# A change to a kernel

A Trainium2 kernel in raw Bass. Each change is traced through the code before it is run; then its result is given, and at the end why.

## The inputs

From the reference program:

~~~python
kernel_name = 'mk_vit_tower_d4_tok_img1024_r4_b042b9'
~~~

The reference program's inputs, by name, type and shape:

~~~text
x: float32 [16, 3, 112, 112]
L0_tok_W1: float32 [768, 256]
L0_tok_b1: float32 [256]
L0_tok_W2: float32 [256, 256]
L0_tok_b2: float32 [256]
L0_attn_Wq: float32 [512, 256]
L0_attn_Wkv_down: float32 [64, 256]
L0_attn_Wk_up: float32 [512, 64]
L0_attn_Wv_up: float32 [512, 64]
L0_attn_Wo: float32 [256, 512]
L0_ffn_Wg: float32 [256, 8]
L0_ffn_Ws1: float32 [256, 512]
L0_ffn_Ws3: float32 [256, 512]
L0_ffn_Ws2: float32 [512, 256]
L0_ffn_We1: float32 [8, 256, 512]
L0_ffn_We3: float32 [8, 256, 512]
L0_ffn_We2: float32 [8, 512, 256]
L1_attn_W1_q: float32 [64, 256]
L1_attn_W2_q: float32 [64, 256]
L1_attn_W1_k: float32 [64, 256]
L1_attn_W2_k: float32 [64, 256]
L1_attn_W_v: float32 [256, 256]
L1_attn_b_v: float32 [256]
L1_attn_W_out: float32 [256, 256]
L1_attn_b_out: float32 [256]
L1_ffn_w1: float32 [1024, 256]
L1_ffn_b1: float32 [1024]
L1_ffn_w2: float32 [256, 1024]
L1_ffn_b2: float32 [256]
L2_attn_Wq: float32 [256, 256]
L2_attn_bq: float32 [256]
L2_attn_Wk: float32 [256, 256]
L2_attn_bk: float32 [256]
L2_attn_Wv: float32 [256, 256]
L2_attn_bv: float32 [256]
L2_attn_Wo: float32 [256, 256]
L2_attn_bo: float32 [256]
L2_attn_conv_w: float32 [16, 16, 3]
L2_attn_conv_b: float32 [16]
L2_ffn_q_proj_w: float32 [128, 256]
L2_ffn_router_w: float32 [48, 128]
L2_ffn_aux_keys: float32 [1024, 128]
L2_ffn_aux_values: float32 [1024, 256]
L2_ffn_reliability_mask: float32 [1024]
L2_ffn_unc_w1: float32 [64, 256]
L2_ffn_unc_b1: float32 [64]
L2_ffn_unc_w2: float32 [1, 64]
L2_ffn_unc_b2: float32 [1]
L2_ffn_gate_w1: float32 []
L2_ffn_gate_bias: float32 []
L3_attn_Wq: float32 [256, 256]
L3_attn_Wk: float32 [256, 256]
L3_attn_Wv: float32 [256, 256]
L3_attn_Wo: float32 [256, 256]
L3_ffn_W_r: float32 [256, 256]
L3_ffn_W_k: float32 [256, 256]
L3_ffn_W_v: float32 [256, 256]
L3_ffn_mu_r: float32 [256]
L3_ffn_mu_k: float32 [256]
~~~

## The kernel

This version passes the check below. Parts that the changes do not touch are left out, as marked.

~~~python
from contextlib import ExitStack
from itertools import zip_longest
import numpy as np
import concourse.bass as bass
from concourse import mybir
ALU = mybir.AluOpType
ACT = mybir.ActivationFunctionType
AX = mybir.AxisListType
F32 = mybir.dt.float32
F16 = mybir.dt.float16
F8 = mybir.dt.float8e4
FR = mybir.dt.float32r
U32 = mybir.dt.uint32
P = 128
IMAGES = 16
TOK = 49
SLOT = 64
PAIR = 2
TILES = IMAGES // PAIR
LANES = 2
STEPS = TILES // LANES
VALID = PAIR * TOK
D = 256
DC = D // P
PATCH = 768
PC = PATCH // P
HEADS = 16
HD = D // HEADS
HPC = P // HD
HPAIRS = HEADS // 2
VW = HD + 1
BIG_HEADS = 8
BIG_HD = 64
BIG_D = BIG_HEADS * BIG_HD
BIG_C = BIG_D // P
BIG_PAIRS = BIG_HEADS // 2
RANK = 64
FF = 512
FFC = FF // P
EXPERTS = 8
BRANCHES = EXPERTS + 1
HALF = IMAGES * TOK // 2
UNITS = FFC * 2
RING = 3
LINES = 6
LC = HEADS * LINES
QFF = 1024
QC = QFF // P
KWIN = 8
KOUT = 6
BLOCKS = 9
KPAD = KOUT * BLOCKS + 2
BLOCKS_A = 5
BOT = 128
RD = 48
RDP = 64
SLOTS = 1024
SC = SLOTS // P
UNC = 64
MASKED = -1e30
EPS = 1e-5
def done(i, lane):
    return i * LANES + (lane + 1)
def tile_of(i, lane):
    return i * LANES + lane
def spread(ap, axis, n):
    out = ap.unsqueeze(axis)
    shape = list(out.shape)
    shape[axis] = n
    return out.broadcast_to(shape)
class Shared:
    def __init__(self, sems, n):
        self.sems, self.base = sems, n * TILES
    def __getitem__(self, name):
        return self.sems[name]
    def done(self, i, lane):
        return i * LANES + (self.base + lane + 1)
class Own:
    def __init__(self, sem):
        self.sem, self.n = sem, 0
class Chain:
    def __init__(self, eng, own, per=0, steps=STEPS):
        self.eng, self.own, self.base, self.per, self.steps = eng, own, own.n, per, steps
        self.i, self.n = 0, own.n
    def enter(self, i):
        self.i, self.n = i, self.base
    def add(self, ins):
        self.n += 1
        ins.then_inc(self.own.sem, 1)
        return self.n
    def wait(self, n):
        self.eng.wait_ge(self.own.sem, self.i * self.per + n if self.per else n)
    def link(self, ins):
        self.wait(self.add(ins))
    def leave(self):
        if not self.per:
            self.own.n = self.n
        elif self.i is not None:
            assert self.n - self.base == self.per, (self.own.sem, self.n - self.base, self.per)
            self.own.n = self.base + self.per * self.steps
def lanes(i):
    return range(LANES) if i is not None else ()
def through(steps):
    for _ in steps:
        pass
def rounds(eng, steps, before):
    through(zip_longest(before, steps(0, None)))
    with eng.Fori(0, STEPS - 1) as i:
        through(steps(i + 1, i))
    return steps(None, STEPS - 1)
def build(nc, a, out, stages=99):
    with ExitStack() as ctx:
        def sb(name, shape, dt=F32):
            return ctx.enter_context(nc.sbuf_tensor(name, shape, dt))
        def sem(name):
            return ctx.enter_context(nc.semaphore(name))
        ps = ctx.enter_context(nc.psum_tensor("ps", [P, 8, 512], F32))
        def bank(lane, k):
            return ps[:, 4 * lane + k, :]
        def banks(lane, k, n):
            return ps[:, 4 * lane + k:4 * lane + k + n, :]
        class Carver:
            def __init__(self, base, size, dt=F32):
                self.base, self.size, self.dt, self.at = base, size, dt, 0
# ... lines 125 to 138 left out
        with nc.sbuf_tensor("experts_lo", [P, RING * expert_words], FR) as experts_lo:
            pass
        experts = sb("experts", [P, RING * expert_words])
        cut = Carver(experts, RING * expert_words)
        expert_up = [cut.take([P, 2, DC, FF]) for _ in range(RING)]
        expert_down = [cut.take([P, FFC, D]) for _ in range(RING)]
        cut = Carver(experts_lo, RING * expert_words, FR)
        up_lo = [cut.take([P, 2, DC, FF], FR) for _ in range(RING)]
        down_lo = [cut.take([P, FFC, D], FR) for _ in range(RING)]
        with nc.sbuf_tensor("up_hi", [P, 2, 2, DC, P], FR) as up_hi:
# ... lines 149 to 151 left out
        LATE = ("memory", "rope", "mix")
        loads = {}
        def load(group, name, view=None, shape=None, dt=F32):
            src = a[name] if view is None else view
            shape = shape or list(src.shape)
            t = late.take(shape, dt) if group in LATE else sb("w_" + name, shape, dt)
            loads.setdefault(group, []).append((t, src))
            return t
        def chunked(name):
            return a[name].rearrange("(c p) n -> p c n", p=P)
        def rows(name, n=P):
            return a[name].unsqueeze(0).broadcast_to([n, a[name].shape[0]])
# ... lines 164 to 224 left out
        def need(eng, group):
            eng.wait_ge(loaded[group], 16 * len(loads[group]))
# ... lines 227 to 250 left out
        with nc.sbuf_tensor("split", [P, split_words], FR) as split:
            pass
        arena = sb("arena", [P, arena_words])
        cut = Carver(padded, 5200)
# ... lines 255 to 265 left out
        def images(ap):
            r = len(ap.shape)
            names = " ".join(f"x{k}" for k in range(r - 1))
            v = ap.rearrange(f"{names} (b s) -> {names} b s", b=PAIR)
            return v[(slice(None),) * r + (slice(0, TOK),)]
        def compact(ap):
            r = len(ap.shape)
            names = " ".join(f"x{k}" for k in range(r - 1))
            return ap.rearrange(f"{names} (b s) -> {names} b s", b=PAIR)
        norm_sems = {k: sem("norm_" + k) for k in ("stats", "veps", "rstd", "xn", "xT_psum", "xT")}
        NORMS = ("big", "experts", "lines", "quant", "conv", "memory", "rope", "mix")
# ... lines 277 to 279 left out
        ATTENTIONS = ("lines", "conv", "rope")
        room_sems = {"room": sem("room")}
        ROOMS = ("big", "lines", "quant", "conv", "memory", "rope", "mix")
        early, late_part = Own(sem("dve_early")), Own(sem("dve_late"))
        own_pool = Own(sem("pool_own"))
        def all_read(dve, room, steps=STEPS):
            dve.wait_ge(room["room"], room.base + LANES * steps + LANES)
        def norm_stats(dve, s, chain, i, src=h, into=None):
            into = meanvar if into is None else into
            for l in range(LANES):
                n = chain.add(nc.vector.bn_stats(stat[:, l], src[:, tile_of(i, l)] if src is h else src[:, l]))
            chain.wait(n)
            nc.vector.memset(spare[:], 0.0)
            for l in range(LANES):
                nc.vector.bn_aggr(into[:, l], stat[:, l]).then_inc(s["stats"], 1)
        def norm_power(pool, s, i, lane):
            pool.wait_ge(s["stats"], s.done(i, lane))
            nc.gpsimd.tensor_tensor(rstd[:, lane, 0:1], meanvar[:, lane, 1:2], eps[:, 0:1],
                                    ALU.add).then_inc(s["veps"], 1)
            pool.wait_ge(s["veps"], s.done(i, lane))
            nc.gpsimd.tensor_tensor(rstd[:, lane, 1:2], rstd[:, lane, 0:1], half_power[:, 0:1],
                                    ALU.pow).then_inc(s["rstd"], 1)
        def norm_apply(dve, s, i, lane):
            dve.wait_ge(s["rstd"], s.done(i, lane))
            nc.vector.tensor_scalar(xn[:, lane], h[:, tile_of(i, lane)], meanvar[:, lane, 0:1],
                                    rstd[:, lane, 1:2], ALU.subtract, ALU.mult).then_inc(s["xn"], 1)
        def norm_turn(pe, s, i, lane):
            pe.wait_ge(s["xn"], s.done(i, lane))
            for c in range(DC):
                mm = pe.transpose(bank(lane, 0)[:, c * P:(c + 1) * P], xn[:, lane, c * P:(c + 1) * P],
                                  ident[:])
            mm.then_inc(s["xT_psum"], 1)
        def norm_keep(act, s, i, lane):
            act.wait_ge(s["xT_psum"], s.done(i, lane))
            nc.scalar.copy(xT[:, lane], bank(lane, 0)[:, 0:D].rearrange("p (c t) -> p c t", c=DC)
                           ).then_inc(s["xT"], 1)
        def norm_keep_twice(act, s, t, i, lane):
            act.wait_ge(s["xT_psum"], s.done(i, lane))
            src = bank(lane, 0)[:, 0:D].rearrange("p (b t) -> p b t", t=SLOT)[:, :, 0:TOK]
            nc.scalar.copy(xD[:, lane].rearrange("p c b j t -> p (c b) j t"), spread(src, 2, 2)
                           ).then_inc(t["xD"], 1)
        def values(pe, s, w, i, lane):
            for b in range(PAIR):
                for c in range(DC):
                    lhs = xD[:, lane, c, b].rearrange("p j t -> p (j t)")
                    mm = pe.matmul(bank(lane, 0)[0:VALID, b * D:(b + 1) * D], lhs, w[:, c],
                                   start=(c == 0), stop=(c == DC - 1))
            mm.then_inc(s["v_psum"], 1)
        def values_keep(act, s, i, before, lane):
            act.wait_ge(s["v_psum"], s.done(i, lane))
            if before is not None:
                act.wait_ge(s["o_psum"], s.done(before, lane))
            v = bank(lane, 0)[0:VALID].rearrange("p (b q j d) -> p b q j d", b=PAIR, j=2, d=HD)
            for j in range(2):
                last = nc.scalar.activation(vbd[:, lane, :, :, j, 0:HD], v[:, :, :, j], ACT.Copy,
                                            scale=vmask[:, j:j + 1])
            last.then_inc(s["v"], 1)
        def softmax_shift(dve, s, chain, sc, probs, i, lane):
            chain.link(nc.vector.tensor_reduce(smax[:, lane], sc, AX.X, ALU.max))
            nc.vector.tensor_tensor(probs, sc, spread(smax[:, lane], 2, TOK),
                                    ALU.subtract).then_inc(s["shifted"], 1)
        def softmax_exp(act, s, probs, scale, i, lane):
            act.wait_ge(s["shifted"], s.done(i, lane))
            nc.scalar.activation(probs, probs, ACT.Exp, scale=scale).then_inc(s["probs"], 1)
        def probs_turn(pe, s, probs, i, lane):
            pe.wait_ge(s["probs"], s.done(i, lane))
            flat = probs.rearrange("p h k -> p (h k)")
            for q in range(HPAIRS):
                mm = pe.transpose(bank(lane, 2 + q // 4)[0:VALID, (q % 4) * P:(q % 4 + 1) * P],
                                  flat[:, q * VALID:(q + 1) * VALID], ident[:])
            mm.then_inc(s["pT_psum"], 1)
        def probs_keep(act, s, pT, i, lane):
            act.wait_ge(s["pT_psum"], s.done(i, lane))
            nc.scalar.copy(pT[:, lane].rearrange("p (g q) t -> p g (q t)", g=2), banks(lane, 2, 2)[0:VALID]
                           ).then_inc(s["pT"], 1)
        def weigh(pe, s, pT, i, lane):
            pe.wait_ge(s["pT"], s.done(i, lane))
            pe.wait_ge(s["v"], s.done(i, lane))
            for b in range(PAIR):
                for q in range(HPAIRS):
                    mm = pe.matmul(bank(lane, 2)[SLOT * b:SLOT * (b + 1), q * 2 * VW:(q + 1) * 2 * VW],
                                   pT[:, lane, q, SLOT * b:SLOT * (b + 1)],
                                   vbd[:, lane, b, q].rearrange("p j d -> p (j d)"),
                                   start=True, stop=True)
            mm.then_inc(s["o_psum"], 1)
        def normalise(dve, s, chain, bias, i, lane):
            dve.wait_ge(s["o_psum"], s.done(i, lane))
            o = bank(lane, 2)[:, 0:HEADS * VW].rearrange("p (h d) -> p h d", h=HEADS)
            chain.link(nc.vector.reciprocal(rden[:, lane], o[:, :, HD]))
            dst = on[:, lane, 0:D].rearrange("p (h d) -> p h d", h=HEADS)
            ins = nc.vector.tensor_tensor(dst, o[:, :, 0:HD], spread(rden[:, lane], 2, HD), ALU.mult)
            if bias is not None:
                chain.link(ins)
                ins = nc.vector.tensor_tensor(on[:, lane, 0:D], on[:, lane, 0:D], bias[:], ALU.add)
            ins.then_inc(s["on"], 1)
        def heads_turn(pe, s, i, lane):
            pe.wait_ge(s["on"], s.done(i, lane))
            for c in range(DC):
                mm = pe.transpose(bank(lane, 3)[:, c * P:(c + 1) * P], on[:, lane, c * P:(c + 1) * P],
                                  ident[:])
            mm.then_inc(s["oT_psum"], 1)
        def heads_keep(act, s, i, lane):
            act.wait_ge(s["oT_psum"], s.done(i, lane))
            nc.scalar.copy(oT[:, lane, 0:DC], bank(lane, 3)[:, 0:D].rearrange("p (c t) -> p c t", c=DC)
                           ).then_inc(s["oT"], 1)
        def project_out(pe, s, w, i, lane):
            pe.wait_ge(s["oT"], s.done(i, lane))
            for c in range(DC):
                mm = pe.matmul(bank(lane, 2)[:, 0:D], oT[:, lane, c], w[:, c],
                               start=(c == 0), stop=(c == DC - 1))
            mm.then_inc(s["y_psum"], 1)
        def residual(dve, s, room, chain, bias, i, lane):
            dve.wait_ge(s["y_psum"], s.done(i, lane))
            n = tile_of(i, lane)
            src = bank(lane, 2)[:, 0:D]
            if bias is not None:
                chain.link(nc.vector.tensor_tensor(y[:, lane], src, bias[:], ALU.add))
                src = y[:, lane]
            nc.vector.tensor_tensor(h[:, n], h[:, n], src, ALU.add).then_inc(room["room"], 1)
        def load_group(sp, g):
            for t, src in loads[g]:
                sp.dma_start(t[:], src).then_inc(loaded[g], 16)
# ... lines 402 to 407 left out
            def sync(sp):
                sp.dma_start(patches[:, 0:2], a["patches"][:, 0:2]).then_inc(patches_in, 16)
                load_group(sp, "tokens")
                sp.dma_start(patches[:, 2:TILES], a["patches"][:, 2:TILES]).then_inc(patches_in, 16)
                for g in ("big", "gate", "lines", "quant", "conv"):
                    if g == "gate":
                        for j in range(RING):
                            sp.dma_start(expert_up[j][:], a["moe_up"][j]).then_inc(weights_in[j], 16)
                            sp.dma_start(expert_down[j][:], a["moe_down"][j]).then_inc(weights_in[j], 16)
                    load_group(sp, g)
# ... lines 418 to 437 left out
            def scalar(act, before):
                need(act, "tokens")
                act.wait_ge(zeroed, 4)
                with act.Fori(0, STEPS) as i:
                    for l in range(LANES):
                        act.wait_ge(u_psum, done(i, l))
                        for m in range(DC):
                            last = nc.scalar.activation(images(hid[:, l, m]),
                                                        compact(bank(l, 0)[:, m * VALID:(m + 1) * VALID]),
                                                        ACT.Silu, bias=b1t[:, m:m + 1])
                        last.then_inc(hid_ready, 1)
            def vector(dve, before):
                need(dve, "tokens")
                with dve.Fori(0, STEPS) as i:
                    for l in range(LANES):
                        dve.wait_ge(y_psum, done(i, l))
                        nc.vector.tensor_tensor(h[:, tile_of(i, l)], bank(l, 1)[:, 0:D], b2t[:],
                                                ALU.add).then_inc(y_room, 1)
                dve.wait_ge(y_room, TILES + LANES)
            def gpsimd(pool):
                nc.gpsimd.memset(rstd[:], 0.0).then_inc(y_room, LANES)
                nc.gpsimd.memset(credit[:], 0.0).then_inc(room_sems["room"], LANES)
            return dict(sync=sync, tensor=tensor, scalar=scalar, vector=vector, gpsimd=gpsimd)
        weights_in = [sem(f"expert_in{j}") for j in range(RING)]
        def big_stage():
# ... lines 463 to 557 left out
            def scalar(act, before):
                need(act, "big")
                def steps(nxt, cur):
                    for l in lanes(nxt):
                        norm_keep(act, s, nxt, l)
                    yield
                    for l in lanes(cur):
# ... lines 565 to 651 left out
            def gpsimd(pool):
                with pool.Fori(0, STEPS) as i:
                    for l in range(LANES):
                        norm_power(pool, s, i, l)
            return dict(tensor=tensor, scalar=scalar, vector=vector, gpsimd=gpsimd)
        def experts_stage():
# ... lines 658 to 689 left out
            def opening(eng, front, before):
                through(zip_longest(before, front(0)))
                with eng.Fori(0, STEPS - 1) as i:
                    through(front(i + 1))
            def sync(sp):
                with sp.Fori(0, BRANCHES // RING - 1) as i:
                    for j in range(RING):
                        sp.wait_ge(e["down"], i * (RING * UNITS) + (j + 1) * UNITS)
                        sp.dma_start(expert_up[j], a["moe_up"][i * RING + (RING + j)]).then_inc(weights_in[j], 16)
                        sp.dma_start(expert_down[j], a["moe_down"][i * RING + (RING + j)]).then_inc(weights_in[j], 16)
                sp.wait_ge(e["down"], BRANCHES * UNITS)
                for g in LATE:
                    load_group(sp, g)
            def tensor(pe, before):
                need(pe, "gate")
                def front(i):
                    yield
                    for l in range(LANES):
                        norm_turn(pe, s, i, l)
                    yield
                    yield
                    for l in range(LANES):
                        pe.wait_ge(s["xT"], s.done(i, l))
                        for c in range(DC):
                            mm = pe.matmul(bank(l, 1)[:, 0:EXPERTS], xT[:, l, c], wg[:, c],
                                           start=(c == 0), stop=(c == DC - 1))
                        mm.then_inc(e["logit_psum"], 1)
# ... lines 717 to 737 left out
                def down(i, unit, j):
                    f, half = unit // 2, unit % 2
                    if half == 0:
                        pe.wait_ge(e["down_split"], i * (RING * FFC) + (j * FFC + f + 1))
                    pe.wait_ge(e["hidden"], i * (RING * UNITS) + (j * UNITS + unit + 1))
                    for m in range(DC):
                        w_hi, w_lo = down_hi[:, f % 2, m * P:(m + 1) * P], down_lo[j][:, f, m * P:(m + 1) * P]
                        for w, x in ((w_hi, hidden_hi), (w_hi, hidden_lo), (w_lo, hidden_hi)):
                            mm = pe.matmul(ps[:, 2 * m + half, 0:HALF], w, x[:, unit % 2], start=False, stop=False)
                    mm.then_inc(e["down"], 1)
# ... lines 748 to 779 left out
            def scalar(act, before):
                need(act, "gate")
                def front(i):
                    for l in range(LANES):
                        act.wait_ge(s["xT_psum"], s.done(i, l))
                        nc.scalar.copy(compact(x_hi[:, :, tile_of(i, l)]),
                                       images(bank(l, 0)[:, 0:D].rearrange("p (c t) -> p c t", c=DC))
                                       ).then_inc(e["x_hi"], 1)
                        norm_keep(act, s, i, l)
                    yield
                opening(act, front, before)
# ... lines 791 to 920 left out
        def small_buffers():
            cut = Carver(arena, arena_words)
            v = {
                "scores": cut.take([P, LANES, HEADS, KPAD]),
                "probs": cut.take([P, LANES, HEADS, TOK]),
                "pT": cut.take([VALID, LANES, HPAIRS, P]),
                "kbd": cut.take([P, LANES, DC * PAIR * HPC * KPAD]),
                "qkT": cut.take([P, LANES, 2 * DC, P]),
            }
            v["qT"] = v["qkT"][:, :, 0:DC]
            v["kT"] = v["qkT"][:, :, DC:]
            return v, cut
        def lines_stage():
# ... lines 934 to 945 left out
            def kbd(lane):
                return v["kbd"][0:LC, lane, 0:PAIR * HEADS * TOK].rearrange(
                    "p (b h k) -> p b h k", b=PAIR, h=HEADS)
# ... lines 949 to 997 left out
            def scalar(act, before):
                need(act, "lines")
                def steps(nxt, cur):
                    for l in lanes(nxt):
                        norm_keep_twice(act, s, t, nxt, l)
                        norm_keep(act, s, nxt, l)
                    for l in lanes(nxt):
                        act.wait_ge(e["qk_psum"], done(nxt, l))
# ... lines 1006 to 1027 left out
            def block_keys(eng, e, i, l, b, name):
                eng.wait_ge(e["kT"], done(i, l))
                keys = v["kT"][0:LC, l, 0, SLOT * b:SLOT * b + TOK]
                (nc.vector if name == "kbd_lo" else nc.gpsimd).tensor_tensor(
                    kbd(l)[:, b], spread(keys, 1, HEADS), spread(line_mask[:], 2, TOK),
                    ALU.mult).then_inc(e[name], 1)
# ... lines 1034 to 1108 left out
        def quant_stage():
# ... lines 1110 to 1116 left out
            QH = QC // 2
# ... lines 1118 to 1146 left out
            def scalar(act, before):
                need(act, "quant")
                def steps(nxt, cur):
                    for l in lanes(cur):
                        act.wait_ge(e["up_lo"], done(cur, l))
                        nc.scalar.copy(spare_act[:, l:l + 1], half_power[:, 0:1])
                        for m in range(QH):
                            last = nc.scalar.activation(images(hq[:, l, m]),
                                                        compact(bank(l, 1)[:, m * VALID:(m + 1) * VALID]),
                                                        ACT.Relu, bias=qb1[:, m:m + 1], saturate=False)
                        last.then_inc(e["h_lo"], 1)
                    yield
                    for l in lanes(nxt):
                        norm_keep(act, s, nxt, l)
                return rounds(act, steps, before)
            def vector(dve, before):
# ... lines 1163 to 1197 left out
            def gpsimd(pool):
                with pool.Fori(0, STEPS) as i:
                    for l in range(LANES):
                        norm_power(pool, s, i, l)
            return dict(tensor=tensor, scalar=scalar, vector=vector, gpsimd=gpsimd)
        def conv_stage():
# ... lines 1204 to 1213 left out
            def kbd(lane, c):
                n = PAIR * HPC * KPAD
                return v["kbd"][:, lane, c * n:(c + 1) * n].rearrange("p (b k h) -> p b k h", b=PAIR, h=HPC)
# ... lines 1217 to 1235 left out
                    yield
                    for l in lanes(nxt):
                        pe.wait_ge(s["xT"], s.done(nxt, l))
                        for side, w in ((1, cwk), (0, cwq)):
                            for m in range(DC):
                                for c in range(DC):
                                    mm = pe.matmul(compact(bank(l, 1)[:, (2 * side + m) * VALID:(2 * side + m + 1) * VALID]),
                                                   w[:, c, m * P:(m + 1) * P], images(xT[:, l, c]),
                                                   start=(c == 0), stop=(c == DC - 1))
                        mm.then_inc(e["qk_psum"], 1)
                    for l in lanes(nxt):
                        pe.wait_ge(t["xD"], t.done(nxt, l))
                        values(pe, t, cwv, nxt, l)
                    yield
                    for l in lanes(cur):
                        probs_turn(pe, t, probs[:, l], cur, l)
                    for l in lanes(cur):
                        weigh(pe, t, pT, cur, l)
                    for l in lanes(cur):
                        heads_turn(pe, t, cur, l)
                    yield
                    for l in lanes(nxt):
                        pe.wait_ge(e["kbd_lo"], done(nxt, l))
                        pe.wait_ge(e["kbd_hi"], done(nxt, l))
                        pe.wait_ge(e["qT"], done(nxt, l))
                        pe.wait_ge(t["v"], t.done(nxt, l))
                        for b in range(PAIR):
                            for c in range(DC):
                                for j in range(BLOCKS):
                                    lhs = kbd(l, c)[:, b, j * KOUT:j * KOUT + KWIN].rearrange("p k h -> p (k h)")
                                    mm = pe.matmul(bank(l, b)[c * SLOT:(c + 1) * SLOT, j * TOK:(j + 1) * TOK],
                                                   lhs, v["qT"][:, l, c, SLOT * b:SLOT * b + TOK],
                                                   start=True, stop=True)
                        mm.then_inc(e["raw_psum"], 1)
                    yield
                    for l in lanes(cur):
                        project_out(pe, t, cwo, cur, l)
                return rounds(pe, steps, before)
            def scalar(act, before):
                need(act, "conv")
                def steps(nxt, cur):
                    for l in lanes(nxt):
                        norm_keep_twice(act, s, t, nxt, l)
                        norm_keep(act, s, nxt, l)
                    yield
                    for l in lanes(cur):
                        softmax_exp(act, t, probs[:, l], 1.0, cur, l)
                    for l in lanes(cur):
                        probs_keep(act, t, pT, cur, l)
                    yield
                    for l in lanes(nxt):
                        values_keep(act, t, nxt, cur, l)
                    yield
                    for l in lanes(cur):
                        heads_keep(act, t, cur, l)
                    yield
                    for l in lanes(nxt):
                        act.wait_ge(e["clear"], 2)
                        act.wait_ge(e["raw_psum"], done(nxt, l))
                        for b in range(PAIR):
                            last = nc.scalar.copy(raw[:, l, b, :, 0:TOK],
                                                  bank(l, b)[:, 0:BLOCKS * TOK].rearrange("p (j q) -> p j q", j=BLOCKS))
                        last.then_inc(e["raw"], 1)
                return rounds(act, steps, before)
            def block_keys(eng, i, l, c, name):
                eng.wait_ge(e["kpad"], done(i, l))
                (nc.vector if name == "kbd_lo" else nc.gpsimd).tensor_tensor(
                    kbd(l, c), spread(kpad[:, l, c], 3, HPC), spread(spread(head_mask[:], 1, KPAD), 1, PAIR),
                    ALU.mult).then_inc(e[name], 1)
            def vector(dve, before):
                need(dve, "conv")
                chain = Chain(dve, early)
                for s3 in range(3):
                    n = chain.add(nc.vector.tensor_tensor(mix[:, s3], spread(taps[:, :, s3], 2, KOUT),
                                                          spread(shifts[:, s3], 1, HEADS), ALU.mult))
                chain.wait(n)
                chain.link(nc.vector.tensor_tensor(mix[:, 0], mix[:, 0], mix[:, 1], ALU.add))
                nc.vector.tensor_tensor(mix[:, 0], mix[:, 0], mix[:, 2], ALU.add).then_inc(e["band"], 1)
                chain.leave()
                first, second = Chain(dve, early, per=LANES), Chain(dve, late_part, per=6 * LANES)
                def steps(nxt, cur):
                    first.enter(nxt)
                    second.enter(cur)
                    if nxt is None:
                        all_read(dve, room, steps=STEPS - 1)
                    if nxt is not None:
                        norm_stats(dve, s, first, nxt)
                    for l in lanes(nxt):
                        norm_apply(dve, s, nxt, l)
                    yield
                    for l in lanes(cur):
                        dve.wait_ge(t["scores"], t.done(cur, l))
                        w = HEADS * KOUT
                        for k0, nb, bk in ((0, BLOCKS_A, 0), (BLOCKS_A, BLOCKS - BLOCKS_A, 1)):
                            n = second.add(nc.vector.tensor_tensor(
                                scores[:, l, :, k0 * KOUT:(k0 + nb) * KOUT].rearrange("p o (j k) -> p j o k", k=KOUT),
                                bank(l, 2 + bk)[:, 0:nb * w].rearrange("p (j o k) -> p j o k", o=HEADS, k=KOUT),
                                spread(spread(cbias[:], 2, KOUT), 1, nb), ALU.add))
                        second.wait(n)
                        softmax_shift(dve, t, second, scores[:, l, :, 0:TOK], probs[:, l], cur, l)
                    yield
                    for l in lanes(nxt):
                        dve.wait_ge(e["qk_psum"], done(nxt, l))
                        dve.wait_ge(e["clear"], 2)
                        qk = bank(l, 1)[:, 0:4 * VALID].rearrange("p (m b k) -> p m b k", m=4, b=PAIR)
                        for c in range(DC):
                            last = nc.vector.tensor_scalar(kpad[:, l, c, :, 1:TOK + 1], qk[:, DC + c], cbk[:, c:c + 1],
                                                           None, ALU.add)
                        last.then_inc(e["kpad"], 1)
                        for c in range(DC):
                            last = nc.vector.tensor_scalar(images(v["qT"][:, l, c]), qk[:, c], cbq[:, c:c + 1],
                                                           float(HD) ** -0.5, ALU.add, ALU.mult)
                        last.then_inc(e["qT"], 1)
                    for l in lanes(nxt):
                        block_keys(dve, nxt, l, 0, "kbd_lo")
                    yield
                    for l in lanes(cur):
                        normalise(dve, t, second, cbv, cur, l)
                    yield
                    yield
                    for l in lanes(cur):
                        residual(dve, t, room, second, cbo, cur, l)
                    first.leave()
                    second.leave()
                    if nxt is None:
                        all_read(dve, room)
                return rounds(dve, steps, before)
            def gpsimd(pool):
                need(pool, "conv")
                pool.wait_ge(norm_sems["stats"], (NORMS.index("conv")) * TILES + 1)
                nc.gpsimd.memset(kpad, 0.0).then_inc(e["clear"], 1)
                nc.gpsimd.memset(raw, 0.0).then_inc(e["clear"], 1)
                with pool.Fori(0, STEPS) as i:
                    for l in range(LANES):
                        norm_power(pool, s, i, l)
                    for l in range(LANES):
                        block_keys(pool, i, l, 1, "kbd_hi")
            return dict(tensor=tensor, scalar=scalar, vector=vector, gpsimd=gpsimd)
        def memory_stage():
            cut = Carver(arena, arena_words)
            scores = cut.take([P, LANES, SLOTS])
            rest = cut.take([P, LANES, SLOTS])
            top = cut.take([P, LANES, 8])
            top_exp = cut.take([P, LANES, 8])
            lowest = cut.take([P, LANES])
            total = cut.take([P, LANES])
            learned = cut.take([P, TILES])
            gate = cut.take([P, TILES])
            mean = cut.take([P, 1])
            cut.at = second_words
            doubt = cut.take([P, TILES, UNC])
            qT = cut.take([BOT, LANES, VALID])
            spread_mv = cut.take([P, LANES, 2])
            logvar = cut.take([P, TILES, 1])
            wT = cut.take([P, LANES, SC, P])
            found = cut.take([P, TILES, D])
            s = Shared(norm_sems, NORMS.index("memory"))
            room = Shared(room_sems, ROOMS.index("memory"))
            e = {k: sem("mem_" + k) for k in (
                "rk_psum", "rk", "q_psum", "q", "rq_psum", "rq", "scores", "rest", "exps", "w", "wT_psum",
                "wT_lo", "wT_hi", "found_psum", "found", "doubt", "logvar", "mean", "added", "learned", "trust",
                "unsure", "gate")}
            def flat(ap):
                return ap.rearrange("p t o -> p (t o)")
            def tensor(pe, before):
                need(pe, "memory")
                pe.wait_ge(ones_set, 1)
                def steps(nxt, cur):
                    for l in lanes(cur):
                        pe.wait_ge(e["rq"], done(cur, l))
                        pe.wait_ge(room["room"], room.done(cur, l))
                        for k in range(2):
                            mm = pe.matmul(bank(l, 2 + k), rqT[0:RDP + 1, l], rkT[:, k * 512:(k + 1) * 512],
                                           start=True, stop=True)
                        mm.then_inc(e["scores"], 1)
                    yield
                    if cur is None:
                        for k in range(2):
                            mm = pe.matmul(bank(0, k)[0:RDP], mrw[:], mkt[:, k * 512:(k + 1) * 512], start=True, stop=True)
                        mm.then_inc(e["rk_psum"], 1)
                        pe.wait_ge(e["rk"], 1)
                    for l in lanes(nxt):
                        norm_turn(pe, s, nxt, l)
                    yield
                    yield
                    for l in lanes(nxt):
                        pe.wait_ge(s["xT"], s.done(nxt, l))
                        for c in range(DC):
                            pe.matmul(bank(l, 1)[:, P:P + UNC], xT[:, l, c], uw1[:, c], start=(c == 0), stop=(c == DC - 1))
                        for c in range(DC):
                            mm = pe.matmul(compact(bank(l, 1)[:, 0:VALID]), mqp[:, c], images(xT[:, l, c]),
                                           start=(c == 0), stop=(c == DC - 1))
                        mm.then_inc(e["q_psum"], 1)
                    yield
                    for l in lanes(cur):
                        pe.wait_ge(e["w"], done(cur, l))
                        for c in range(SC):
                            mm = pe.transpose(bank(l, 2 + c // 4)[:, (c % 4) * P:(c % 4 + 1) * P],
                                              scores[:, l, c * P:(c + 1) * P], ident[:])
                        mm.then_inc(e["wT_psum"], 1)
                    yield
                    for l in lanes(nxt):
                        pe.wait_ge(e["q"], done(nxt, l))
                        pe.matmul(bank(l, 0)[0:RDP, 0:VALID], mrw[:], qT[:, l], start=True, stop=True
                                  ).then_inc(e["rq_psum"], 1)
                    yield
                    for l in lanes(cur):
                        pe.wait_ge(e["wT_lo"], done(cur, l))
                        pe.wait_ge(e["wT_hi"], done(cur, l))
                        for c in range(SC):
                            mm = pe.matmul(bank(l, 2)[:, 0:D], wT[:, l, c], mvv[:, c],
                                           start=(c == 0), stop=(c == SC - 1))
                        mm.then_inc(e["found_psum"], 1)
                through(rounds(pe, steps, before))
                pe.wait_ge(e["logvar"], 1)
                pe.wait_ge(e["found"], 1)
                pe.matmul(bank(0, 1)[:, 0:TILES], counted[:], flat(logvar), start=True, stop=True).then_inc(e["mean"], 1)
            def scalar(act, before):
                need(act, "memory")
                def steps(nxt, cur):
                    if cur is None:
                        act.wait_ge(e["rk_psum"], 1)
                        nc.scalar.mul(rkT[0:RDP].rearrange("p (g n) -> p g n", g=2), banks(0, 0, 2)[0:RDP],
                                      float(RD) ** -0.5).then_inc(e["rk"], 1)
                    for l in lanes(nxt):
                        norm_keep(act, s, nxt, l)
                    yield
                    for l in lanes(cur):
                        act.wait_ge(e["rest"], done(cur, l))
                        nc.scalar.activation(scores[:, l].rearrange("p (g n) -> p g n", g=2), banks(l, 2, 2), ACT.Exp,
                                             bias=lowest[:, l:l + 1])
                        nc.scalar.activation(top_exp[:, l], top[:, l], ACT.Exp, bias=lowest[:, l:l + 1],
                                             accum_out=total[:, l:l + 1]).then_inc(e["exps"], 1)
                    for l in lanes(cur):
                        act.wait_ge(e["wT_psum"], done(cur, l))
                        nc.scalar.copy(wT[:, l, 0:4], bank(l, 2).rearrange("p (c t) -> p c t", c=4)
                                       ).then_inc(e["wT_lo"], 1)
                through(rounds(act, steps, before))
                act.wait_ge(e["found"], 1)
                nc.scalar.activation(flat(logvar), flat(logvar), ACT.Ln, bias=one[:, 0:1]).then_inc(e["logvar"], 1)
                nc.scalar.activation(doubt, doubt, ACT.Gelu).then_inc(e["doubt"], 1)
                act.wait_ge(e["learned"], 1)
                nc.scalar.activation(learned, learned, ACT.Sigmoid, bias=scalars[:, 0:1]).then_inc(e["trust"], 1)
                act.wait_ge(e["unsure"], 1)
                nc.scalar.activation(gate, flat(logvar), ACT.Sigmoid, scale=scalars[:, 1:2], bias=scalars[:, 2:3]
                                     ).then_inc(e["gate"], 1)
            def vector(dve, before):
                need(dve, "memory")
                first, second = Chain(dve, early, per=5 * LANES + 1), Chain(dve, late_part, per=3 * LANES)
                def steps(nxt, cur):
                    first.enter(nxt)
                    second.enter(cur)
                    if nxt is None:
                        all_read(dve, room, steps=STEPS - 1)
                    if nxt is not None:
                        norm_stats(dve, s, first, nxt)
                    yield
                    for l in lanes(cur):
                        dve.wait_ge(e["scores"], done(cur, l))
                        scored = banks(l, 2, 2).rearrange("p g n -> p (g n)")
                        nc.vector.memset(spare_late[:, l:l + 1], 0.0)
                        n = second.add(nc.vector.max(top[:, l], scored))
                        second.wait(n)
                        second.add(nc.vector.tensor_scalar(lowest[:, l:l + 1], top[:, l, 0:1], -1.0, None, ALU.mult))
                        nc.vector.match_replace(rest[:, l], top[:, l], scored, MASKED).then_inc(e["rest"], 1)
                    yield
                    for l in lanes(nxt):
                        norm_apply(dve, s, nxt, l)
                    yield
                    for l in lanes(cur):
                        dve.wait_ge(e["exps"], done(cur, l))
                        nc.vector.scalar_tensor_tensor(out=scores[:, l], in0=rest[:, l], scalar=0.5 * MASKED,
                                                       in1=scores[:, l], op0=ALU.is_lt, op1=ALU.mult
                                                       ).then_inc(e["w"], 1)
                    yield
                    for l in lanes(nxt):
                        dve.wait_ge(e["q_psum"], done(nxt, l))
                        first.add(nc.vector.tensor_tensor(doubt[:, tile_of(nxt, l)], bank(l, 1)[:, P:P + UNC], ub1[:], ALU.add))
                        nc.vector.tensor_copy(qT[:, l], bank(l, 1)[:, 0:VALID]).then_inc(e["q"], 1)
                    yield
                    for l in lanes(cur):
                        dve.wait_ge(e["wT_psum"], done(cur, l))
                        nc.vector.tensor_copy(wT[:, l, 4:8], bank(l, 3).rearrange("p (c t) -> p c t", c=4)
                                              ).then_inc(e["wT_hi"], 1)
                    yield
                    for l in lanes(nxt):
                        dve.wait_ge(e["rq_psum"], done(nxt, l))
                        nc.vector.tensor_copy(images(rqT[0:RDP, l]), compact(bank(l, 0)[0:RDP, 0:VALID])).then_inc(e["rq"], 1)
                    for l in lanes(nxt):
                        dve.wait_ge(s["xn"], s.done(nxt, l))
                        n = first.add(nc.vector.bn_stats(stat[:, l], xn[:, l]))
                    if nxt is not None:
                        first.wait(n)
                        first.add(nc.vector.memset(spare[:], 0.0))
                    for l in lanes(nxt):
                        n = first.add(nc.vector.bn_aggr(spread_mv[:, l], stat[:, l]))
                    if nxt is not None:
                        first.wait(n)
                    for l in lanes(nxt):
                        first.add(nc.vector.tensor_copy(logvar[:, tile_of(nxt, l)], spread_mv[:, l, 1:2]))
                    yield
                    for l in lanes(cur):
                        dve.wait_ge(e["found_psum"], done(cur, l))
                        second.link(nc.vector.reciprocal(total[:, l:l + 1], total[:, l:l + 1]))
                        nc.vector.tensor_scalar(found[:, tile_of(cur, l)], bank(l, 2)[:, 0:D], total[:, l:l + 1], None,
                                                ALU.mult).then_inc(room["room"], 1)
                    first.leave()
                    second.leave()
                    if nxt is None:
                        all_read(dve, room)
                through(rounds(dve, steps, before))
                chain = Chain(dve, early)
                chain.add(nc.vector.memset(spare[:], 0.0))
                nc.vector.memset(mean, 0.0).then_inc(e["found"], 1)
                dve.wait_ge(e["doubt"], 1)
                chain.link(nc.vector.tensor_tensor(doubt, doubt, spread(uw2[:], 1, TILES), ALU.mult))
                nc.vector.tensor_reduce(learned, doubt, AX.X, ALU.add).then_inc(e["learned"], 1)
                dve.wait_ge(e["mean"], 1)
                chain.link(nc.vector.tensor_reduce(mean, bank(0, 1)[:, 0:TILES], AX.X, ALU.add))
                chain.link(nc.vector.tensor_scalar(mean, mean, 1e-6, None, ALU.add))
                chain.link(nc.vector.reciprocal(mean, mean))
                chain.link(nc.vector.tensor_scalar(flat(logvar), flat(logvar), mean, 0.5, ALU.mult, ALU.mult))
                dve.wait_ge(e["trust"], 1)
                chain.link(nc.vector.scalar_tensor_tensor(out=flat(logvar), in0=learned, scalar=2.5, in1=flat(logvar),
                                                          op0=ALU.mult, op1=ALU.add))
                nc.vector.tensor_scalar(flat(logvar), flat(logvar), 0.0, 5.0, ALU.max, ALU.min).then_inc(e["unsure"], 1)
                dve.wait_ge(e["gate"], 1)
                chain.link(nc.vector.tensor_tensor(found, found, spread(gate, 2, D), ALU.mult))
                dve.wait_ge(e["added"], TILES)
                chain.link(nc.vector.tensor_tensor(h[:], h[:], found, ALU.add))
                chain.leave()
            def gpsimd(pool):
                with pool.Fori(0, STEPS) as i:
                    for l in range(LANES):
                        norm_power(pool, s, i, l)
                    for l in range(LANES):
                        pool.wait_ge(s["xn"], s.done(i, l))
                        nc.gpsimd.tensor_tensor(h[:, tile_of(i, l)], h[:, tile_of(i, l)], xn[:, l], ALU.add
                                                ).then_inc(e["added"], 1)
            return dict(tensor=tensor, scalar=scalar, vector=vector, gpsimd=gpsimd)
        def rope_stage():
            v, cut = small_buffers()
            scores, probs, pT = v["scores"], v["probs"], v["pT"]
            turned = cut.take([P, LANES, 2 * D])
            swapped = cut.take([P, LANES, 2 * D])
            s = Shared(norm_sems, NORMS.index("rope"))
            t = Shared(attention_sems, ATTENTIONS.index("rope"))
            room = Shared(room_sems, ROOMS.index("rope"))
            e = {k: sem("rope_" + k) for k in ("qk_psum", "turned", "qkT_psum", "kT", "kbd_lo", "kbd_hi")}
            def kbd(lane, c):
                n = PAIR * HPC * TOK
                return v["kbd"][:, lane, c * n:(c + 1) * n].rearrange("p (b h k) -> p b h k", b=PAIR, h=HPC)
            def tensor(pe, before):
                need(pe, "rope")
                def steps(nxt, cur):
                    for l in lanes(cur):
                        pe.wait_ge(e["kbd_lo"], done(cur, l))
                        pe.wait_ge(e["kbd_hi"], done(cur, l))
                        pe.wait_ge(room["room"], room.done(cur, l))
                        for b in range(PAIR):
                            for c in range(DC):
                                mm = pe.matmul(bank(l, 2 + c)[SLOT * b:SLOT * (b + 1), 0:HPC * TOK],
                                               v["qT"][:, l, c, SLOT * b:SLOT * (b + 1)],
                                               kbd(l, c)[:, b].rearrange("p h k -> p (h k)"), start=True, stop=True)
                        mm.then_inc(t["scores"], 1)
                    for l in lanes(cur):
                        pe.wait_ge(t["v"], t.done(cur, l))
                    yield
                    for l in lanes(nxt):
                        norm_turn(pe, s, nxt, l)
                    yield
                    yield
                    for l in lanes(nxt):
                        pe.wait_ge(s["xT"], s.done(nxt, l))
                        for c in range(DC):
                            mm = pe.matmul(bank(l, 1), xT[:, l, c], rwqk[:, c], start=(c == 0), stop=(c == DC - 1))
                        mm.then_inc(e["qk_psum"], 1)
                    for l in lanes(nxt):
                        pe.wait_ge(t["xD"], t.done(nxt, l))
                        values(pe, t, rwv, nxt, l)
                    yield
                    for l in lanes(cur):
                        probs_turn(pe, t, probs[:, l], cur, l)
                    for l in lanes(cur):
                        weigh(pe, t, pT, cur, l)
                    for l in lanes(cur):
                        heads_turn(pe, t, cur, l)
                    yield
                    for l in lanes(nxt):
                        pe.wait_ge(e["turned"], done(nxt, l))
                        for k in range(2 * DC):
                            mm = pe.transpose(bank(l, 1)[:, k * P:(k + 1) * P], turned[:, l, k * P:(k + 1) * P], ident[:])
                        mm.then_inc(e["qkT_psum"], 1)
                    yield
                    for l in lanes(cur):
                        project_out(pe, t, rwo, cur, l)
                return rounds(pe, steps, before)
            def scalar(act, before):
                need(act, "rope")
                def steps(nxt, cur):
                    for l in lanes(nxt):
                        norm_keep_twice(act, s, t, nxt, l)
                        norm_keep(act, s, nxt, l)
                    yield
                    for l in lanes(cur):
                        softmax_exp(act, t, probs[:, l], float(HD) ** -0.5, cur, l)
                    for l in lanes(cur):
                        probs_keep(act, t, pT, cur, l)
                    yield
                    for l in lanes(nxt):
                        values_keep(act, t, nxt, cur, l)
                    yield
                    for l in lanes(cur):
                        heads_keep(act, t, cur, l)
                    yield
                    for l in lanes(nxt):
                        act.wait_ge(e["qkT_psum"], done(nxt, l))
                        nc.scalar.copy(v["qkT"][:, l], bank(l, 1).rearrange("p (c t) -> p c t", t=P)
                                       ).then_inc(e["kT"], 1)
                return rounds(act, steps, before)
            def block_keys(eng, i, l, c, name):
                eng.wait_ge(e["kT"], done(i, l))
                (nc.vector if name == "kbd_lo" else nc.gpsimd).tensor_tensor(
                    kbd(l, c), spread(images(v["kT"][:, l, c]), 2, HPC),
                    spread(spread(head_mask[:], 2, TOK), 1, PAIR), ALU.mult).then_inc(e[name], 1)
# ... lines 1661 to 1707 left out
            def gpsimd(pool):
                need(pool, "rope")
                with pool.Fori(0, STEPS) as i:
                    for l in range(LANES):
                        norm_power(pool, s, i, l)
                    for l in range(LANES):
                        block_keys(pool, i, l, 1, "kbd_hi")
# ... lines 1715 to 1730 left out
            def mu(ap, side):
                return spread(spread(ap[:, side * DC:(side + 1) * DC], 2, PAIR), 3, TOK)
            def blocks(ap):
                return ap.rearrange("p (c b) k -> p c b k", b=PAIR)
            def sync(sp):
                with sp.Fori(0, STEPS) as i:
                    for l in range(LANES):
                        for b in range(PAIR):
                            sp.wait_ge(e["h"], done(i, l))
                            sp.dma_start(out[i * (LANES * PAIR) + (PAIR * l + b)],
                                         h[SLOT * b:SLOT * b + TOK, tile_of(i, l)]).then_inc(stored, 16)
                sp.wait_ge(stored, 16 * IMAGES)
# ... lines 1743 to 1822 left out
            def gpsimd(pool):
                with pool.Fori(0, STEPS) as i:
                    for l in range(LANES):
                        norm_power(pool, s, i, l)
# ... lines 1827 to 1830 left out
        def run(eng, name):
            before = ()
            for part in parts:
                if name in ("sync", "gpsimd"):
                    if name in part:
                        part[name](eng)
                else:
                    before = part[name](eng, before) or ()
            through(before)
# ... lines 1840 to 1860 left out
        def _(pool):
            nc.gpsimd.memset(padded[:], 0.0).then_inc(zeroed, 1)
            nc.gpsimd.memset(half_power[:], -0.5).then_inc(zeroed, 1)
            nc.gpsimd.memset(eps[:], EPS).then_inc(zeroed, 1)
            nc.gpsimd.memset(one[:], 1.0).then_inc(zeroed, 1)
            pool.wait_ge(zeroed, 4)
            nc.gpsimd.memset(rqT[RDP:RDP + 1], 1.0).then_inc(ones_set, 1)
            pool.wait_ge(ones_set, 1)
            run(pool, "gpsimd")
        @block.tensor
        def _(pe):
            run(pe, "tensor")
        @block.scalar
        def _(act):
            run(act, "scalar")
        @block.vector
        def _(dve):
            dve.wait_ge(zeroed, 4)
            run(dve, "vector")
            if stages >= 9:
                return
            nc.vector.tensor_copy(y[:, 0, 0:1], h[:, 0, 0:1]).then_inc(final_ready, 1)
def lay_out(x):
    f = np.float32
    t = {k: np.asarray(v) for k, v in x.items()}
    def turned(w):
        return np.ascontiguousarray(w.T)
    def column(v):
        v = v.reshape(-1, v.shape[-1] // P, P).transpose(2, 0, 1)
        return np.ascontiguousarray(v)
# ... lines 1891 to 1895 left out
    def by_chunk(w):
        return w.reshape(BIG_HEADS, BIG_HD, -1)[order].reshape(BIG_D, -1)
# ... lines 1898 to 1905 left out
    for b in range(PAIR):
        causal[SLOT * b:SLOT * b + TOK] = np.where(k[None] <= k[:, None], 0.0, MASKED)
        cos[SLOT * b:SLOT * b + TOK] = np.cos(angle)
        sin[SLOT * b:SLOT * b + TOK] = np.sin(angle) * np.tile([-1, 1], HD // 2)
# ... lines 1910 to 1921 left out
    return {
# ... lines 1923 to 1931 left out
        "ramp": np.tile(np.arange(EXPERTS, dtype=f), (P, 1)),
# ... lines 1933 to 1959 left out
def kernel(**inputs):
    import concourse.bacc as bacc
    from concourse.bass_utils import run_bass_kernel_spmd
    nc = bacc.Bacc("TRN2", target_bir_lowering=False, num_devices=1)
    arrays, a = {}, {}
    for name, v in lay_out(inputs).items():
        arrays["in_" + name] = v
        a[name] = nc.dram_tensor("in_" + name, v.shape, mybir.dt.from_np(v.dtype), kind="ExternalInput").ap()
    out = nc.dram_tensor("out_h", (IMAGES, TOK, D), F32, kind="ExternalOutput").ap()
    build(nc, a, out)
    r = run_bass_kernel_spmd(nc, [arrays], core_ids=[0])
    return r.results[0]["out_h"]
~~~

## The check

Each version is built for the chip and then run in the instruction-level simulator with its race detector on. The run must end, and the outputs must be finite and agree with the reference within bounds. A version can fail by a data race, a semaphore race, a deadlock, NaN or inf, wrong values, a read of memory that it has not written, or a refusal by the build. The simulator fills memory that was never written with NaN and refuses most reads of bytes that still belong to an earlier tile. The race detector takes semaphore waits and drains, with what follows from them, as order. Queue order serves between TensorE's matmuls and transposes, except in the row-tile case below; on another engine it does not order a compute instruction's write after an earlier compute instruction's read, whatever the distance. It also counts as data races, when nothing orders them, two engines on one PSUM bank and 32-partition quadrant, reads included; two matmuls from different row tiles of one tiling mode into one bank and quadrant; and two Pool instructions in which different Q7 cores both read or both write the same 16 partitions, the cores being counted from each operand's start partition. A wait on an engine's compute instruction covers its earlier compute instructions. Most reads of SBUF or PSUM bytes last written under another tensor's name are refused, padding included.

## Change 1, to the kernel above

~~~diff
--- before.py
+++ after.py
@@ -1457,15 +1457,16 @@
                         act.wait_ge(e["rk_psum"], 1)
                         nc.scalar.mul(rkT[0:RDP].rearrange("p (g n) -> p g n", g=2), banks(0, 0, 2)[0:RDP],
                                       float(RD) ** -0.5).then_inc(e["rk"], 1)
-                    for l in lanes(nxt):
-                        norm_keep(act, s, nxt, l)
-                    yield
                     for l in lanes(cur):
                         act.wait_ge(e["rest"], done(cur, l))
                         nc.scalar.activation(scores[:, l].rearrange("p (g n) -> p g n", g=2), banks(l, 2, 2), ACT.Exp,
                                              bias=lowest[:, l:l + 1])
                         nc.scalar.activation(top_exp[:, l], top[:, l], ACT.Exp, bias=lowest[:, l:l + 1],
                                              accum_out=total[:, l:l + 1]).then_inc(e["exps"], 1)
+                    yield
+                    for l in lanes(nxt):
+                        norm_keep(act, s, nxt, l)
+                    yield
                     for l in lanes(cur):
                         act.wait_ge(e["wT_psum"], done(cur, l))
                         nc.scalar.copy(wT[:, l, 0:4], bank(l, 2).rearrange("p (c t) -> p c t", c=4)
~~~

### Trace

1. One hunk, in `memory_stage.scalar.steps`. The old order was rk scaling, `norm_keep(nxt)`, yield, the two Exp activations of `cur`, the wT copy. The new order is rk scaling, Exp activations of `cur`, yield, `norm_keep(nxt)`, yield, wT copy. It touches `xT`, bank(l,0), banks 2 and 3, `scores`, `top_exp`, `total`, the semaphores `xT` and `exps`, and the generator's segment count (2 becomes 3). No operand or shape changes.

2. Middle trip, steps(2, 1). ACT waits `e["rest"]` for done(1, l), which is 3 and 4. DVE reaches `match_replace` after `norm_stats(2)` and `e["scores"]` of trip 1. PE issues those scores first, after `e["rq"]` from the previous call. None of these needs xT of trip 2, so `exps` is reached. ACT then waits `xT_psum` of trip 2: PE `norm_turn` needs xn, and DVE does `norm_apply(2)` in the segment after `rest`. PE continues with `q_psum`, then waits `w`, and DVE has `exps`. `wT_psum` follows and ACT copies. No cycle within the loop.

3. Does the move lose an order on bank(l,0) or xT? The next PE writer of bank(l,0) is the rq matmul. It follows PE's own `pe.wait_ge(s["xT"], ...)`, so norm_keep's read is complete. ACT's rewrite of xT waits on transposes that come after PE's xT reads. Both are closed by those waits.

4. Exp reads banks 2 and 3 after `rest`, so DVE's reads of lane l are over. PE overwrites them only after `e["w"]`, which DVE raises after waiting `exps`. `lowest` precedes `match_replace` on DVE, so the `rest` wait covers it. For `total`, the previous DVE reader precedes the awaited `rest` increment. These accesses stay ordered.

5. First trip: `rounds` runs `through(zip_longest(before, steps(0, None)))`. `before` is the last steps(None, 3) of the preceding stage. `ROOMS` and `NORMS` both place conv before memory; the `parts` list itself is left out. At each index the conv segment is emitted first, then the memory segment.

6. ACT conv segments with cur=3, nxt=None are: 0 empty; 1 `softmax_exp` then `probs_keep`; 2 empty; 3 `heads_keep`; 4 empty. ACT memory segments with nxt=0, cur=None are now: 0 the wait on `rk_psum` and `mul`; 1 `norm_keep(0)`; 2 empty. ACT's stream becomes: rk mul, softmax_exp(3), probs_keep(3), norm_keep(0), heads_keep(3). Formerly norm_keep(0) stood before softmax_exp(3).

7. PE memory segments are: 0 empty; 1 rk matmuls, wait `rk`, `norm_turn(0)`; 2 empty; 3 `pe.wait_ge(s["xT"], s.done(0, l))` and the q matmuls. In which conv segment does PE issue `probs_turn(3)`? Printed lines show a yield, the nxt matmuls, a yield, then `probs_turn`. The start of conv's `tensor` is left out, so the index is at least 2 and not fully visible. Rope and memory have the form cur work, yield, `norm_turn(nxt)`, yield, yield, nxt matmuls. With that form in conv, `probs_turn` has index 4.

8. With index 4, PE emits the memory wait for `xT` of trip 0 (memory segment 3) before conv's `probs_turn(3)` (segment 4). ACT stands in `probs_keep(3)` at `act.wait_ge(s["pT_psum"], s.done(3, 0))`. That increment comes from `probs_turn(3)` on PE. PE waits `xT`, incremented only by `norm_keep(0)`, which is behind `probs_keep(3)` on ACT. Each waits for the other.

9. Can another engine break it? `pT_psum` is incremented only by `probs_turn`, and xT only by `norm_keep`, for this share of the counts. DVE can supply `shifted(3)` in segment 1 and xn(0) in segment 2, but neither wait involves it further. At index 3 or less, conv's segment would precede the xT wait and the cycle would vanish. That reading needs conv to have fewer hidden yields than its neighbours.

10. At the other end, memory drains with `through(rounds(act, steps, before))`, so the added yield does not reach rope. steps(None, 3) has an empty norm_keep and works as in step 2.

11. Weighing: buffers and banks remain ordered, and the steady loop runs. The entry from conv into memory puts ACT's `norm_keep(0)` behind `probs_keep(3)`, while PE most likely demands xT before `probs_turn(3)`. The forecast is a deadlock there, on every schedule; the unprinted head of conv's tensor code is the only doubt.

Verdict before the run: it deadlocks (chance of passing: 9 in 100).

### Result

The version deadlocked.

~~~text
DeadlockException: Deadlock detected!
simulate(): machine quiescent with 60 timeline(s) still parked — deadlock:
  core 0 I-2682: parked on SemWait { wait: SyncWait { sync_type: semaphore, id: 117, ant_name: Some("norm_xT"), wait_mode: sem_ge_imm, wait_value: Some(41), wait_reg: None }, receive_overhead_ns: 29 }
  core 0 I-3785: parked on SemWait { wait: SyncWait { sync_type: semaphore, id: 124, ant_name: Some("small_pT_psum"), wait_mode: sem_ge_imm, wait_value: Some(15), wait_reg: None }, receive_overhead_ns: 8 }
[cut]
~~~

## Trying a fix

Step 8 names this fault: norm_xT at 41 is 5 * 8 + 1, the first norm_keep of memory, and small_pT_psum at 15 is 8 + 6 + 1, conv's last trip, lane 0. The added yield between the Exp loop and norm_keep sets it off.

~~~diff
--- before.py
+++ after.py
@@ -1464,5 +1464,4 @@
                         nc.scalar.activation(top_exp[:, l], top[:, l], ACT.Exp, bias=lowest[:, l:l + 1],
                                              accum_out=total[:, l:l + 1]).then_inc(e["exps"], 1)
-                    yield
                     for l in lanes(nxt):
                         norm_keep(act, s, nxt, l)
~~~

With cur None the Exp loop is empty, so norm_keep(0) returns to segment 0, ahead of conv's probs_keep(3), and the entry stream matches the passing kernel. Inside the loop Exp still precedes norm_keep, where steps 2 to 4 find no cycle and no lost order. The remaining risk is a race in that new loop order, hidden so far by the deadlock; the waits on rest and xT_psum appear to cover it. Chance of passing: 94 in 100.

The patched version passed the check.

The run confirms that the deadlock is gone and that Exp before `norm_keep` holds in the loop without a race; the patched version was not run on a chip. The patch cures the fault. Inside the loop a yield emits nothing, so the order that the change asked for stays. It gives up only the segment boundary, so memory's first `norm_keep` again precedes conv's last `softmax_exp`. Keeping the yield and issuing `norm_keep` before it where `cur is None` would be another place to mend (not run).

## Why change 1 failed

The deciding rule comes from the code: each engine meets its waits in emitted order, and `rounds` fixes that order at the seam with `zip_longest(before, steps(0, None))`. Before the change, `norm_keep` stood in ACT's segment 0, which protected the entry into memory. The Trainium skill's page "Debugging Trainium Hangs" lists unsatisfiable semaphore waits as a cause of kernel hangs, so a chip would likely hang too (not run).

The trace in hindsight. Step 8 decided it. Step 7 rested on left-out lines: "With that form in conv, `probs_turn` has index 4" was inferred from rope and memory. The deadlock settles that the index is above 3, which closes the doubt in step 9. The patched version keeps Exp ahead of `norm_keep` and passes, which supports steps 2 to 4 on the steady loop and the buffers. No second fault showed.

To carry over. When a yield or a block moves in a stage whose generators are zipped with the previous stage's tail, write out the merged order per engine at the seam and look for a cycle: where one engine waits on the new stage before it issues what another engine's old tail needs, that other engine must be able to issue the awaited work without first passing its tail's wait. The passing kernel has such an early wait on PE, and it is harmless there because ACT issues `norm_keep(0)` ahead of `probs_keep(3)`. The steady loop alone does not show this.
